# Two-layer transformer decoder with attention, cross-attention and routed expert feed-forward

A Trainium2 kernel in Tile, and a series of changes to it. Each change is traced through the code, then its result is given.

The kernel keeps 2048 tokens as four groups `x[g]` in SBUF and passes them through attention, cross-attention and expert feed-forward stages of two layers. In the last stage `route` scatters every token twice into the DRAM tile `rows`, sorted by expert, with its destination row in column `D` and its weight in column `D + 1`; unused rows hold a copy of `empty`. `l1_ffn` then runs 47 blocks of 128 rows: `load_block` works three blocks ahead on the sync queue, `first` computes the gated hidden layer, and `second`, one block behind, normalises the result and scatters it to `ybuf`. Tile derives semaphores from the tile accesses, `behind` adds synchronised edges from DMAs to earlier DMAs, and `apart` exempts scatters from dependencies among themselves because their rows are distinct. PSUM comes from four one-bank slots of `bank()` and two two-bank slots of `bank2()`.

## The inputs

The reference program's inputs, by name, type and shape:

~~~text
x: float32 [32, 64, 128]
ctx_512: float32 [32, 64, 64]
itok_BxS2xS_0_7: int32 [32, 64, 64]
L0_attn_wq: float32 [128, 128]
L0_attn_bq: float32 [128]
L0_attn_wk: float32 [128, 128]
L0_attn_bk: float32 [128]
L0_attn_wv: float32 [128, 128]
L0_attn_bv: float32 [128]
L0_attn_wo: float32 [128, 128]
L0_attn_bo: float32 [128]
L0_xattn_Wq: float32 [128, 1024]
L0_xattn_Wk: float32 [64, 1024]
L0_xattn_Wv: float32 [64, 1024]
L0_xattn_Wo: float32 [1024, 128]
L0_xattn_bo: float32 [128]
L0_ffn_W1: float32 [128, 32]
L0_ffn_b1: float32 [32]
L0_ffn_W2: float32 [32, 8]
L0_ffn_b2: float32 [8]
L0_ffn_Wa: float32 [8, 128, 512]
L0_ffn_Wb: float32 [8, 512, 128]
L1_attn_Wq: float32 [128, 128]
L1_attn_Wk: float32 [128, 128]
L1_attn_Wv: float32 [128, 128]
L1_attn_Wo: float32 [128, 128]
L1_attn_norm_w: float32 [16]
L1_xattn_proj_in: float32 [8, 256, 128]
L1_xattn_proj_out: float32 [8, 128, 256]
L1_ffn_Wr: float32 [128, 16]
L1_ffn_br: float32 [16]
L1_ffn_W1: float32 [16, 128, 512]
L1_ffn_W3: float32 [16, 128, 512]
L1_ffn_W2: float32 [16, 512, 128]
L1_ffn_gamma: float32 [16, 128]
L1_ffn_beta: float32 [16, 128]
~~~

## The kernel

This version passes the check below. Parts that the changes do not touch are left out, as marked.

~~~python
from contextlib import ExitStack
import concourse.bass as bass
import concourse.tile as tile
from concourse import mybir
from concourse.masks import make_identity
from concourse._compat import with_exitstack
F32 = mybir.dt.float32
I32 = mybir.dt.int32
U32 = mybir.dt.uint32
AF = mybir.ActivationFunctionType
ALU = mybir.AluOpType
AX = mybir.AxisListType
PSUM = bass.MemoryType.PSUM
P = 128
D = 128
B, S = 32, 64
T = B * S
NG = 4
GT = 4
NT = NG * GT
GN = GT * P
EPS = 1e-5
@with_exitstack
def decoder_kernel(ctx: ExitStack, tc: tile.TileContext, a: dict, out: bass.AP):
    nc = tc.nc
    V, A, G, PE = nc.vector, nc.scalar, nc.gpsimd, nc.tensor
    const = ctx.enter_context(tc.tile_pool(name="const", bufs=1))
    small = ctx.enter_context(tc.tile_pool(name="small", bufs=3))
    act = ctx.enter_context(tc.tile_pool(name="act", bufs=2))
    ps1 = ctx.enter_context(tc.tile_pool(name="ps1", bufs=4, space=PSUM))
    ps2 = ctx.enter_context(tc.tile_pool(name="ps2", bufs=2, space=PSUM))
    def bank():
        return ps1.tile([P, 512], F32, tag="b1", name="b1")
    def bank2():
        return ps2.tile([P, 1024], F32, tag="b2", name="b2")
    def v3(ap, n):
        return ap.rearrange("p (a b) -> p a b", a=n)
    def load(name, shape, src, eng=None):
        t = const.tile(shape, F32, tag=name, name=name)
        (eng or nc.sync).dma_start(t, src)
        return t
    def column(name):
        ap = a[name]
        return load(name, [ap.shape[0], 1], ap.unsqueeze(1))
    def bcast(name, eng=None):
        ap = a[name]
        return load(name, [P, ap.shape[0]], ap.partition_broadcast(P), eng)
    x = []
    for g in range(NG):
        xg = const.tile([P, GT, D], F32, tag=f"x{g}", name=f"x{g}")
# ... lines 51 to 74 left out
    gate_i = const.tile([P, NT, 64], I32, tag="gate_i", name="gate_i")
# ... lines 76 to 79 left out
    ident = const.tile([P, P], F32, tag="ident", name="ident")
    make_identity(nc, ident)
    nhalf = const.tile([P, 32], F32, tag="nhalf", name="nhalf")
    G.memset(nhalf, -0.5)
    def keep(ap, pattern, base, mult, op=ALU.is_ge):
        G.affine_select(
            out=ap, in_=ap, compare_op=op, fill=0.0, base=base,
            pattern=pattern, channel_multiplier=mult,
        )
    def block_mask(name, nblk, width, size):
        m = const.tile([P, nblk, width], F32, tag=name, name=name)
        G.memset(m, 1.0)
        keep(m, [[-size, nblk], [0, width]], 0, 1)
        keep(m, [[size, nblk], [0, width]], size - 1, -1)
        return m
# ... lines 95 to 97 left out
    causal = const.tile([P, P], F32, tag="causal", name="causal")
# ... lines 99 to 101 left out
    def before(n):
        m = const.tile([P, n, n], F32, tag=f"before{n}", name=f"before{n}")
        G.memset(m, 1.0)
        keep(m, [[1, n], [-1, n]], 0, 0, ALU.is_gt)
        return m
    before8 = before(8)
    def rsqrt(dst, src, n, scale=1.0):
        G.tensor_scalar(dst, src, scale, EPS, ALU.mult, ALU.add)
        G.tensor_tensor(dst, dst, nhalf[:, :n], ALU.pow)
    def moments(src):
        st = small.tile([P, GT, 6], F32, tag="st", name="st")
        mv = small.tile([P, GT, 2], F32, tag="mv", name="mv")
        for t in range(GT):
            V.bn_stats(st[:, t, :], src[:, t, :])
        for t in range(GT):
            V.bn_aggr(mv[:, t, :], st[:, t, :])
        rs = small.tile([P, GT], F32, tag="rs", name="rs")
        rsqrt(rs, mv[:, :, 1], GT)
        return mv, rs
    def normalised(g):
        mv, rs = moments(x[g])
        xn = act.tile([P, GT, D], F32, tag="xn", name="xn")
        for t in range(GT):
            V.tensor_scalar(
                xn[:, t, :], x[g][:, t, :], mv[:, t, 0:1], rs[:, t : t + 1],
                ALU.subtract, ALU.mult,
            )
        return xn
    def turned(xn, xT=None):
        pt = bank()
        for t in range(GT):
            PE.transpose(pt[:, t * P : (t + 1) * P], xn[:, t, :], ident)
        if xT is None:
            xT = act.tile([P, GN], F32, tag="xT", name="xT", bufs=3)
        A.copy(xT, pt)
        return xT
    def layernorm(g):
        xn = normalised(g)
        return xn, turned(xn)
    background = []
    def advance():
        while background:
            if next(background[0], StopIteration) is StopIteration:
                background.pop(0)
            else:
                return
    def over_tiles(ap, n=GT):
        return ap.unsqueeze(1).to_broadcast([P, n, ap.shape[1]])
    def add_to_x(g, psum):
        V.tensor_tensor(x[g], v3(psum, GT), x[g], ALU.add)
    def softmax_numerator(lg, n, e):
        mx = small.tile([P, n], F32, tag=f"mx{e}", name="mx")
        V.tensor_reduce(mx, lg, AX.X, ALU.max)
        V.tensor_tensor(
            lg, lg, mx.unsqueeze(2).to_broadcast([P, n, e]), ALU.subtract
        )
        A.activation(lg, lg, AF.Exp)
    def top_weights(w, p, n, e, k, below):
# ... lines 160 to 162 left out
        rank = act.tile(shape, F32, tag="rank", name="rank", bufs=1)
        eq = act.tile(shape, F32, tag="eq", name="eq", bufs=1)
# ... lines 165 to 168 left out
        rk = small.tile([P, n, e], F32, tag=f"rk{e}", name="rk")
        V.tensor_reduce(rk, rank, AX.X, ALU.add)
        V.scalar_tensor_tensor(w, rk, k - 0.5, p, ALU.is_lt, ALU.mult)
        tot = small.tile([P, n], F32, tag=f"tot{e}", name="tot")
# ... lines 173 to 176 left out
    def l0_attn():
        with tc.tile_pool(name="la", bufs=2) as la:
            def fm(dst, e, r):
                V.scalar_tensor_tensor(dst, e, 1.0, r, ALU.min, ALU.add)
            def project(g):
# ... lines 182 to 191 left out
                kvb = la.tile([P, GT, 256], F32, tag="kvb", name="kvb")
                V.tensor_tensor(kvb, v3(pkv, GT), over_tiles(l0_bkv), ALU.add)
                qe = la.tile([P, GN], F32, tag="qe", name="qe")
                A.activation(qe, pq, AF.Exp, bias=l0_bq)
                qr = la.tile([P, GN], F32, tag="qr", name="qr")
                A.activation(qr, pq, AF.Relu, bias=l0_bq)
                ke = la.tile([P, GT, D], F32, tag="ke", name="ke")
                A.activation(ke, kvb[:, :, 0:D], AF.Exp)
                kr = la.tile([P, GT, D], F32, tag="kr", name="kr")
                G.tensor_scalar(kr, kvb[:, :, 0:D], 0.0, None, ALU.max)
                va = la.tile([P, GT, D + 1], F32, tag="va0", name="va0")
                G.memset(va[:, :, D : D + 1], 1.0)
                A.copy(va[:, :, 0:D], kvb[:, :, D : 2 * D])
                kf = la.tile([P, GT, D], F32, tag="kf", name="kf")
                fm(kf, ke, kr)
                qf = la.tile([P, GN], F32, tag="qf", name="qf")
                fm(qf, qe, qr)
                return qf, kf, va
            def summed(qf, kf, va):
                kvm = []
                for j in range(2):
# ... lines 213 to 219 left out
                    m = la.tile([P, GT, D + 16], F32, tag=f"kvm{j}", name=f"kvm{j}")
# ... lines 221 to 229 left out
            def attend(g, qf, kvm):
# ... lines 231 to 238 left out
                z = la.tile([P, GT, 16], F32, tag="z", name="z")
                V.tensor_scalar(z, po[:, :, D : D + 16], 1e-6, None, ALU.add)
                V.reciprocal(z, z)
                o = la.tile([P, GT, 16, 8], F32, tag="o0", name="o0")
# ... lines 243 to 248 left out
            def project_out(g, o):
# ... lines 250 to 255 left out
                oT = la.tile([P, GN], F32, tag="oT", name="oT")
# ... lines 257 to 277 left out
    def x0_load(pool):
# ... lines 279 to 283 left out
        ):
            raw0[name] = pool.tile(shape, F32, tag=f"x0_{name}", name=f"x0_{name}")
# ... lines 286 to 291 left out
    def x0_products():
        with tc.tile_pool(name="xp", bufs=1) as xp:
            x0_wq, x0_wk, x0_wv, x0_wo = (raw0[n] for n in ("wq", "wk", "wv", "wo"))
            wqT = xp.tile([P, 8, D], F32, tag="wqT", name="wqT")
            wkT = xp.tile([P, 8, 64], F32, tag="wkT", name="wkT")
            wvT = xp.tile([P, 8, 64], F32, tag="wvT", name="wvT")
# ... lines 298 to 329 left out
    def x0_context(n):
        for h in range(2 * n, 2 * n + 2):
            pt = bank()
            for i in range(4):
                PE.transpose(pt[:, i * P : (i + 1) * P], ctx_km[:, 4 * h + i, :], ident)
            (A.copy if h % 2 else V.tensor_copy)(ctx_mk[:, 4 * h : 4 * h + 4, :], v3(pt, 4))
    def l0_xattn():
        with tc.tile_pool(name="xa", bufs=2) as xa:
            def project(g):
                _, xT = layernorm(g)
                G.tensor_tensor(x[g], x[g], over_tiles(x0_bo), ALU.add)
                qT = xa.tile([P, 8, GN], F32, tag="qT", name="qT")
                for c in range(8):
                    pq = bank()
                    PE.matmul(
                        pq, x0_a[:, c].rearrange("p r k -> p (r k)"), xT, start=True, stop=True
                    )
                    (V.tensor_copy if c % 4 == 3 else A.copy)(qT[:, c, :], pq)
                return qT
            def scores(i, qT):
# ... lines 350 to 359 left out
                mx = small.tile([P, 16], F32, tag="smx", name="smx")
                V.tensor_reduce(mx, ps3, AX.X, ALU.max)
                e = xa.tile([P, 16, 64], F32, tag="e", name="e", bufs=4)
# ... lines 363 to 366 left out
                sm = small.tile([P, 16], F32, tag="ssm", name="ssm")
# ... lines 368 to 373 left out
            def values(i, pr):
                pT = xa.tile([P, 8, P], F32, tag="pT", name="pT")
                uT = xa.tile([P, 8, P], F32, tag="uT", name="uT")
# ... lines 377 to 406 left out
    def down(h, w, nf):
        py = v3(bank(), GT)
        for t in range(GT):
            for c in range(nf):
                PE.matmul(
                    py[:, t, :], h[:, c, t * P : (t + 1) * P], w[:, c, :],
                    start=c == 0, stop=c == nf - 1,
                )
        return py
    def weighted_add(g, py, w, e):
        for t in range(GT):
            xt = x[g][:, t, :]
            i = g * GT + t
            V.scalar_tensor_tensor(
                xt, py[:, t, :], w[:, i, e : e + 1], xt, ALU.mult, ALU.add
            )
    gate = const.tile([P, NT, 8], F32, tag="gate", name="gate")
    RB = B // 2
    ZB = 3
    ZN = (3 * RB - 8) // ZB + 8
    ZS = ZN * ZB
    ET = mybir.EngineType
    IN_RANGE = "made on the chip from sums of zeros and ones"
    zp_pool = tc.tile_pool(name="zp", bufs=2)
    zp = zp_pool.__enter__()
    zx, zacc, ztab, zidx, zzone = [], [], [], [], []
    for r in range(2):
# ... lines 434 to 437 left out
        ):
            lst.append(zp.tile(shape, dt, tag=f"{name}{r}", name=f"{name}{r}", bufs=1))
    in_zone = zp.tile([P, P], F32, tag="in_zone", name="in_zone", bufs=1)
    ahead = zp.tile([P, P], F32, tag="ahead", name="ahead", bufs=1)
    zones_before = zp.tile([P, P], F32, tag="zones_before", name="zones_before", bufs=1)
    places = zp.tile([P, ZS], F32, tag="places", name="places", bufs=1)
    zsteps = zp.tile([P, 6], F32, tag="zsteps", name="zsteps", bufs=1)
    of_pair = zp.tile([P, 2], F32, tag="of_pair", name="of_pair", bufs=1)
    pooled = zp.tile([P, B], F32, tag="pooled", name="pooled", bufs=1)
    xw_pool = tc.tile_pool(name="xw", bufs=1)
    xw = xw_pool.__enter__()
    x0_a = xw.tile([P, 8, 2, 64], F32, tag="x0_a", name="x0_a")
    x0_m = xw.tile([P, 8, D], F32, tag="x0_m", name="x0_m")
    ctx_km = xw.tile([P, B, P], F32, tag="ctx_km", name="ctx_km")
    ctx_mk = xw.tile([P, B, P], F32, tag="ctx_mk", name="ctx_mk")
    zone_routed = set()
    def zone_constants():
# ... lines 455 to 466 left out
        z8 = zp.tile([P, 8], F32, tag="z8", name="z8", bufs=1)
# ... lines 468 to 477 left out
    def zone_in(g):
        r, c = divmod(g, 2)
        xn = normalised(g)
        yield
        xT = turned(xn, zx[r][:, c * GN : (c + 1) * GN])
        G.tensor_tensor(x[g], x[g], xn, ALU.add)
        V.tensor_reduce(pooled[:, 8 * g : 8 * g + 8], v3(xT, 8), AX.X, ALU.add)
        if c == 1:
            yield from zone_route(r)
    def zone_route(r):
        yield
        ph = bank()
        PE.matmul(
            ph[0:32, 0:RB], f0_w1, pooled[:, r * RB : (r + 1) * RB], start=True, stop=True
        )
        h = small.tile([32, RB], F32, tag="rh", name="rh")
        A.activation(h, ph[0:32, 0:RB], AF.Tanh, bias=f0_b1, scale=1.0 / S)
        hr = zp.tile([32, 8, RB], F32, tag="rhr", name="rhr")
        V.tensor_copy(hr, h.unsqueeze(1).to_broadcast([32, 8, RB]))
# ... lines 497 to 499 left out
        lg = zp.tile([P, 1, 8], F32, tag="lg8", name="lg8")
        V.tensor_tensor(lg[:, 0, :], pl[:, 0:8], f0_b2, ALU.add)
        softmax_numerator(lg, 1, 8)
        w8 = zp.tile([P, 1, 8], F32, tag="w8", name="w8")
        rk = top_weights(w8, lg, 1, 8, 3, before8)
        own = hm8.rearrange("p e o -> p (e o)")
        t8 = zp.tile([P, 2, 8], F32, tag="t8", name="t8")
        V.scalar_tensor_tensor(t8[:, 0, :], rk[:, 0, :], 2.5, own, ALU.is_lt, ALU.mult)
        V.tensor_tensor(t8[:, 1, :], w8[:, 0, :], own, ALU.mult)
        sw = zp.tile([P, 2], F32, tag="sw", name="sw")
        V.tensor_reduce(sw, t8, AX.X, ALU.add)
        wrep = zp.tile([P, P], F32, tag="wrep", name="wrep")
# ... lines 512 to 515 left out
        n = zp.tile([P, 1], F32, tag="zn", name="zn")
        V.tensor_copy(n, pn[:, 0:1])
        over = zp.tile([P, 6], F32, tag="zover", name="zover")
        V.tensor_scalar(over, zsteps, n, None, ALU.is_lt)
        nb = zp.tile([P, 1], F32, tag="znb", name="znb")
        V.tensor_reduce(nb, over, AX.X, ALU.add)
# ... lines 522 to 525 left out
        slot = zp.tile([P, 1], F32, tag="zslot", name="zslot")
        V.tensor_copy(slot, pslot[:, 0:1])
        at = zp.tile([P, ZS], F32, tag="zat", name="zat")
# ... lines 529 to 533 left out
        V.tensor_copy(zzone[r], pt[0:1, 128 : 128 + ZS].rearrange("p (k b) -> p k b", b=ZB)[:, :, 0])
        V.tensor_scalar(zidx[r], pt[0:1, 0:ZS], float(RB), None, ALU.add)
        pw = bank()
        PE.matmul(pw[:, 0:ZS], wrep, at, start=True, stop=True)
        V.tensor_copy(ztab[r], pw[:, 0:ZS])
        zone_routed.add(r)
    def l0_ffn():
        with tc.tile_pool(name="f0", bufs=2) as f0:
            gi = f0.tile([P, NT * 64], F32, tag="gi", name="gi", bufs=1)
            G.tensor_copy(gi, gate_i.rearrange("p t k -> p (t k)"))
            def gate_of(e):
                m = f0.tile([P, NT, 64], F32, tag="gm", name="gm")
                V.scalar_tensor_tensor(
                    m.rearrange("p t k -> p (t k)"), gi, float(e),
                    gate_w.rearrange("p t k -> p (t k)"), ALU.is_equal, ALU.mult,
                )
                V.tensor_reduce(gate[:, :, e], m, AX.X, ALU.add)
            def load_weights(r, k):
                z = nc.sync.value_load(zzone[r][0:1, k : k + 1], min_val=0, max_val=7)
                wa = zp.tile([D, 512], F32, tag="wa", name="wa", bufs=3)
                nc.sync.dma_start(
                    wa, a["L0_ffn_Wa"][bass.ds(z, 1)].rearrange("o d f -> (o d) f")
                )
                wb = zp.tile([P, 4, D], F32, tag="wb", name="wb", bufs=3)
                nc.sync.dma_start(
                    wb, a["L0_ffn_Wb"][bass.ds(z, 1)].rearrange("o (c p) d -> p (o c) d", p=P)
                )
                return wa, wb
            def columns(r, k, engine):
                _, v = nc.values_load_multi_w_load_instructions(
                    zidx[r][0:1, ZB * k : ZB * k + ZB], engines=[engine], min_val=0,
                    max_val=RB, skip_runtime_bounds_check_because=IN_RANGE,
                )
                return [bass.ds(i * S, S) for i in v]
            def first(r, k, wa, wb):
                xb = zp.tile([P, ZB, S], F32, tag="xb", name="xb", bufs=3)
                for i, c in enumerate(columns(r, k, ET.Pool)):
                    G.tensor_copy(xb[:, i, :], zx[r][:, c])
                ph = v3(bank2(), 4)
                for c in range(4):
                    PE.matmul(
                        ph[:, c, 0 : ZB * S], wa[:, c * P : (c + 1) * P],
                        xb.rearrange("p i n -> p (i n)"), start=True, stop=True,
                    )
                h = zp.tile([P, 4, ZB * S], F32, tag="zh", name="zh")
                A.activation(h, ph[:, :, 0 : ZB * S], AF.Gelu_apprx_tanh)
                return h
            def second(r, k, h, wa, wb):
                py = bank()[:, 0 : ZB * S]
                for c in range(4):
                    PE.matmul(py, wb[:, c, :], h[:, c, :], start=c == 0, stop=c == 3)
                for i, c in enumerate(columns(r, k, ET.DVE)):
                    to = zacc[r][:, c]
                    p = ZB * k + i
                    V.scalar_tensor_tensor(
                        to, py[:, i * S : (i + 1) * S], ztab[r][:, p : p + 1], to,
                        ALU.mult, ALU.add,
                    )
            def add_round(r):
                for g in range(2 * r, 2 * r + 2):
                    pt = bank()
                    for t in range(GT):
                        c = ((g % 2) * GT + t) * P
                        PE.transpose(pt[:, t * P : (t + 1) * P], zacc[r][:, c : c + P], ident)
                    add_to_x(g, pt)
            while 0 not in zone_routed:
                advance()
            work = [(r, k) for r in range(2) for k in range(ZN)]
            loaded = {i: load_weights(*work[i]) for i in range(2)}
            held = None
            for i, (r, k) in enumerate(work):
                if i + 2 < len(work):
                    while work[i + 2][0] not in zone_routed:
                        advance()
                    loaded[i + 2] = load_weights(*work[i + 2])
                w = loaded.pop(i)
                h = first(r, k, *w)
                if held is not None:
                    second(*held)
                    if held[1] == ZN - 1:
# ... lines 614 to 620 left out
    def l1_attn(following):
        with tc.tile_pool(name="lc", bufs=2) as lc:
            wo_n = lc.tile([D, D], F32, tag="wo_n", name="wo_n", bufs=1)
            V.tensor_scalar(wo_n, l1_woT, l1_nw, None, ALU.mult)
            def project(g):
                _, xT = layernorm(g)
                pq, pk, pv = bank(), bank(), bank()
                PE.matmul(pq, l1_wqT, xT, start=True, stop=True)
                PE.matmul(pk, l1_wkT, xT, start=True, stop=True)
                for t in range(GT):
                    c = slice(t * P, (t + 1) * P)
                    PE.matmul(pv[:, c], xT[:, c], l1_wvT, start=True, stop=True)
                qT = lc.tile([P, GN], F32, tag="qT3", name="qT3")
                A.copy(qT, pq)
                kT = lc.tile([P, GN], F32, tag="kT3", name="kT3")
                A.copy(kT, pk)
                va = lc.tile([P, GT, 8, 17], F32, tag="va", name="va")
# ... lines 638 to 641 left out
            def spread(t, qT):
                c = slice(t * P, (t + 1) * P)
                qx = lc.tile([P, 8, P], F32, tag="qx", name="qx")
                (G if t % 2 else V).tensor_tensor(
                    qx, over_tiles(qT[:, c], 8), hm8.to_broadcast([P, 8, P]), ALU.mult
                )
                return qx
            def score(t, qx, kT):
                c = slice(t * P, (t + 1) * P)
                ps = bank2()
                for h in range(2):
                    PE.matmul(
                        ps[:, h * 512 : (h + 1) * 512], kT[:, c],
                        qx[:, 4 * h : 4 * h + 4, :].rearrange("p h n -> p (h n)"),
                        start=True, stop=True,
                    )
                sT = lc.tile([P, 8, P], F32, tag="sT", name="sT")
                V.tensor_tensor(sT, v3(ps, 8), over_tiles(causal, 8), ALU.mult)
                return sT
            def attend(t, sT, va, on):
                po = v3(bank()[:, 0 : 8 * 17], 8)
                for h in range(8):
                    PE.matmul(po[:, h, :], sT[:, h, :], va[:, t, h, :], start=True, stop=True)
                dn = small.tile([P, 8], F32, tag="dn", name="dn")
                V.tensor_scalar(dn, po[:, :, 16], -1.0, 1.0, ALU.mult, ALU.max)
                V.tensor_tensor(dn, po[:, :, 16], dn, ALU.max)
                V.reciprocal(dn, dn)
                V.tensor_tensor(
                    on[:, t], po[:, :, 0:16], dn.unsqueeze(2).to_broadcast([P, 8, 16]),
                    ALU.mult,
                )
            def rmsnorm(on):
                on3 = on.rearrange("p t h d -> p (t h) d")
                sq = lc.tile([P, 32, 16], F32, tag="sq", name="sq")
                G.tensor_tensor(sq, on3, on3, ALU.mult)
                ss = small.tile([P, 32], F32, tag="ss", name="ss")
                V.tensor_reduce(ss, sq, AX.X, ALU.add)
                rsqrt(ss, ss, 32, 1.0 / 16)
                G.tensor_tensor(on3, on3, ss.unsqueeze(2).to_broadcast([P, 32, 16]), ALU.mult)
            def project_out(g, on):
                pt = bank()
                for t in range(GT):
                    PE.transpose(
                        pt[:, t * P : (t + 1) * P],
                        on[:, t].rearrange("p h d -> p (h d)"), ident,
                    )
                oT = lc.tile([P, GN], F32, tag="oT3", name="oT3")
                A.copy(oT, pt)
                py = bank()
                for t in range(GT):
                    c = slice(t * P, (t + 1) * P)
                    PE.matmul(py[:, c], oT[:, c], wo_n, start=True, stop=True)
                add_to_x(g, py)
            groups, spreads, scored = {}, {}, {}
            for i in range(NT + 5):
                g, t = divmod(i, GT)
                if i < NT:
                    if t == 0:
                        on = lc.tile([P, GT, 8, 16], F32, tag="on", name="on", bufs=3)
                        groups[g] = (*project(g), on)
                    spreads[i] = spread(t, groups[g][0])
                if 0 <= i - 1 < NT:
                    g, t = divmod(i - 1, GT)
                    scored[i - 1] = score(t, spreads.pop(i - 1), groups[g][1])
                if 0 <= i - 2 < NT:
                    g, t = divmod(i - 2, GT)
                    attend(t, scored.pop(i - 2), *groups[g][2:])
                    if t == GT - 1:
                        rmsnorm(groups[g][3])
                if i >= 8 and i % GT == 0:
                    project_out(i // GT - 2, groups[i // GT - 2][3])
                if i == 13 or 16 <= i < NT + 4:
                    next(following)
    def x1_load(x1):
        wi = x1.tile([D, 8, 256], F32, tag="wi", name="wi", bufs=1)
        wo = x1.tile([P, 8, 2, D], F32, tag="wo", name="wo", bufs=1)
        for e in range(8):
            nc.sync.dma_start(wi[:, e, :], a["pinT"][e])
            nc.sync.dma_start(wo[:, e], a["poutT"][e].rearrange("(c p) d -> p c d", p=P))
        return wi, wo
    def l1_xattn(x1, wi, wo, finished):
        xTs = {}
        def first(e, g):
            h = x1.tile([P, 2, GN], F32, tag="h", name="h")
            for c in range(2):
                ph = bank()
                PE.matmul(
                    ph, wi[:, e, c * P : (c + 1) * P], xTs[g], start=True, stop=True
                )
                A.activation(h[:, c, :], ph, AF.Relu)
            return h
        def second(e, g, h):
            weighted_add(g, down(h, wo[:, e], 2), gate, e)
            if e == 7:
                background.append(finished(g))
        held = None
        xn = normalised(0)
        yield
        xTs[0] = turned(xn)
        for g in range(NG):
            for e in range(8):
                if e == (4 if g == 0 else 0) and g + 1 < NG:
                    xn = normalised(g + 1)
                if e == (6 if g == 0 else 2) and g + 1 < NG:
                    xTs[g + 1] = turned(xn)
                h = first(e, g)
                if held is not None:
                    second(*held)
                advance()
# ... lines 751 to 756 left out
    CAP = T
    NB = (2 * T - E5) // P + E5
    RW = D + 2
    SPARE = 2 * T
    dram = ctx.enter_context(
        tc.tile_pool(name="dram", bufs=1, space=bass.MemoryType.DRAM)
    )
    rows = dram.tile([E5 * CAP + NB * P, RW], F32, tag="rows", name="rows")
    ybuf = dram.tile([2 * T + NB * P, D], F32, tag="ybuf", name="ybuf")
    sync_data = mybir.DependencyInfo(
        mybir.DependencyClass.Sync, mybir.DependencyReason.DATA
    )
    def raw(i):
        return getattr(i, "ins", i)
    def behind(i, others):
        for o in others:
            tc.add_manual_dep(raw(i), raw(o).name, sync_data, reason="reads its rows")
    def apart(i, key):
        tc.declare_no_dep(raw(i), group=key, reason="distinct rows")
        tc.add_to_no_dep_group(key, raw(i))
    w16 = const.tile([P, NT, E5], F32, tag="w16", name="w16")
    given = const.tile([P, E5], F32, tag="given", name="given")
    empty = const.tile([P, RW], F32, tag="empty", name="empty")
    iota16 = const.tile([P, E5], F32, tag="iota16", name="iota16")
    dest = const.tile([P, NT, 2], F32, tag="dest", name="dest")
    before_p = const.tile([P, P], F32, tag="before_p", name="before_p")
    ones_p = const.tile([P, P], F32, tag="ones_p", name="ones_p")
    steps = const.tile([P, E5], F32, tag="steps", name="steps")
    blocks = const.tile([1, NB], F32, tag="blocks", name="blocks")
    filled, scattered = [], []
    def l1_ffn_constants():
        G.memset(empty, 0.0)
        G.iota(
            empty[:, D : D + 1], pattern=[[0, 1]], base=SPARE, channel_multiplier=1,
            allow_small_or_imprecise_dtypes=True,
        )
        exact = dict(allow_small_or_imprecise_dtypes=True)
        G.iota(iota16, pattern=[[1, E5]], base=0, channel_multiplier=0, **exact)
        G.iota(given, pattern=[[CAP, E5]], base=0, channel_multiplier=0, **exact)
        G.iota(steps, pattern=[[P, E5]], base=0, channel_multiplier=0, **exact)
        G.iota(blocks, pattern=[[1, NB]], base=0, channel_multiplier=0, **exact)
        G.iota(dest, pattern=[[P, NT], [T, 2]], base=0, channel_multiplier=1, **exact)
        G.memset(ones_p, 1.0)
        G.memset(before_p, 1.0)
        keep(before_p, [[1, P]], 0, -1, ALU.is_gt)
        n = rows.shape[0] // P
        for j in range(0, n, 64):
            m = min(64, n - j)
            filled.append(
                nc.sync.dma_start(
                    rows[j * P : (j + m) * P, :].rearrange("(j p) d -> p j d", p=P),
                    empty.unsqueeze(1).to_broadcast([P, m, RW]),
                )
            )
    def route(g):
        xn = normalised(g)
        yield
        xT = turned(xn)
        yield
        pl = bank()
        for t in range(GT):
            PE.matmul(
                pl[:, 16 * t : 16 * t + 16], xT[:, t * P : (t + 1) * P], f1_wr,
                start=True, stop=True,
            )
        lg = f1.tile([P, GT, E5], F32, tag="lg16", name="lg16")
        V.tensor_tensor(lg, v3(pl[:, 0 : 16 * GT], GT), over_tiles(f1_br), ALU.add)
        softmax_numerator(lg, GT, E5)
        top = f1.tile([P, GT, 8], F32, tag="top", name="top")
        at = f1.tile([P, GT, 8], U32, tag="at", name="at")
# ... lines 827 to 829 left out
        atf = f1.tile([P, GT, 2], F32, tag="atf", name="atf")
        V.tensor_copy(atf, at[:, :, 0:2])
        m = f1.tile([P, 2, GT, E5], F32, tag="m", name="m")
# ... lines 833 to 837 left out
        both = f1.tile([P, GT, E5], F32, tag="both", name="both")
# ... lines 839 to 844 left out
        rank = f1.tile([P, GT, E5], F32, tag="rank16", name="rank16")
# ... lines 846 to 848 left out
        slot = f1.tile([P, GT, 2], F32, tag="slot", name="slot")
        picked = f1.tile([P, 2, GT, E5], F32, tag="picked", name="picked")
# ... lines 851 to 853 left out
        sloti = f1.tile([P, GT, 2], I32, tag="sloti", name="sloti")
        V.tensor_copy(sloti, slot)
        tot = small.tile([P, GT], F32, tag="tot16", name="tot16")
        V.tensor_tensor(tot, top[:, :, 0], top[:, :, 1], ALU.add)
        V.reciprocal(tot, tot)
        xr = f1.tile([P, GT, 2, RW], F32, tag="xr", name="xr")
        tok = slice(g * GT, (g + 1) * GT)
        for k in range(2):
            A.copy(xr[:, :, k, 0:D], xn)
        V.tensor_copy(xr[:, :, :, D], dest[:, tok, :])
        V.tensor_tensor(
            xr[:, :, :, D + 1], top[:, :, 0:2], tot.unsqueeze(2).to_broadcast([P, GT, 2]),
            ALU.mult,
        )
        for t in range(GT):
            for k in range(2):
                i = G.indirect_dma_start(
                    out=rows, out_offset=bass.IndirectOffsetOnAxis(ap=sloti[:, t, k : k + 1], axis=0),
                    in_=xr[:, t, k, :], in_offset=None,
                )
                apart(i, "rows")
                behind(i, filled)
                scattered.append(i)
        wg = w16[:, tok, :]
        for k in range(2):
# ... lines 879 to 883 left out
    def add_betas(g):
        wg = w16[:, g * GT : (g + 1) * GT, :]
        pw = bank()
        for t in range(GT):
            PE.transpose(pw[0:16, t * P : (t + 1) * P], wg[:, t, :], ident)
        wT = f1.tile([16, GN], F32, tag="wT", name="wT")
        A.copy(wT, pw[0:16, :])
        pb = bank()
        for t in range(GT):
            c = slice(t * P, (t + 1) * P)
            PE.matmul(pb[:, c], wT[:, c], f1_beta, start=True, stop=True)
        add_to_x(g, pb)
    def block_table():
        n = f1.tile([1, E5], F32, tag="n", name="n", bufs=1)
        V.scalar_tensor_tensor(n, iota16[0:1], float(-CAP), given[0:1], ALU.mult, ALU.add)
        over = f1.tile([1, E5, E5], F32, tag="over", name="over", bufs=1)
        V.tensor_tensor(
            over, n.unsqueeze(2).to_broadcast([1, E5, E5]),
            steps[0:1].unsqueeze(1).to_broadcast([1, E5, E5]), ALU.is_gt,
        )
        nb = f1.tile([1, E5], F32, tag="nb", name="nb", bufs=1)
        V.tensor_reduce(nb, over, AX.X, ALU.add)
        end = f1.tile([1, E5], F32, tag="end", name="end", bufs=1)
        V.tensor_tensor_scan(end, ones_p[0:1, 0:E5], nb, 0.0, ALU.mult, ALU.add)
        past = f1.tile([1, NB, E5], F32, tag="past", name="past", bufs=1)
        V.tensor_tensor(
            past, blocks.unsqueeze(2).to_broadcast([1, NB, E5]),
            end.unsqueeze(1).to_broadcast([1, NB, E5]), ALU.is_ge,
        )
        tab = f1.tile([1, 2, NB], F32, tag="tab", name="tab", bufs=1)
        V.tensor_reduce(tab[:, 0, :], past, AX.X, ALU.add)
        V.tensor_tensor(past, past, nb.unsqueeze(1).to_broadcast([1, NB, E5]), ALU.mult)
        start = f1.tile([1, NB], F32, tag="start", name="start", bufs=1)
        V.tensor_reduce(start, past, AX.X, ALU.add)
        V.tensor_tensor(start, blocks, start, ALU.subtract)
        V.scalar_tensor_tensor(
            tab[:, 1, :], tab[:, 0, :], float(CAP // P), start, ALU.mult, ALU.add
        )
        V.tensor_scalar(tab[:, 0, :], tab[:, 0, :], float(E5 - 1), None, ALU.min)
        tabi = f1.tile([1, 2, NB], I32, tag="tabi", name="tabi", bufs=1)
        V.tensor_copy(tabi, tab)
        return tabi
    def f2_load(f2):
        w2 = f2.tile([P, E5 * 512], F32, tag="w2", name="w2", bufs=1)
        for e in range(0, E5, 4):
            nc.sync.dma_start(
                w2[:, e * 512 : (e + 4) * 512].rearrange("p (e c d) -> p e c d", e=4, c=4),
                a["L1_ffn_W2"][e : e + 4].rearrange("e (c p) d -> p e c d", p=P),
            )
        gamma = f2.tile([P, E5 * D], F32, tag="gamma", name="gamma", bufs=1)
        nc.sync.dma_start(gamma, a["gamma_row"].partition_broadcast(P))
        return w2, gamma
    def l1_ffn(f2, w2, gamma):
        tabi = block_table()
        written = []
        def load_block(b):
            e = nc.sync.value_load(tabi[0:1, 0, b : b + 1], min_val=0, max_val=E5 - 1)
            r = nc.sync.value_load(
                tabi[0:1, 1, b : b + 1], min_val=0, max_val=rows.shape[0] // P - 1
            )
            xb = f2.tile([P, RW], F32, tag="xb", name="xb", bufs=7)
            behind(nc.sync.dma_start(xb, rows[bass.ds(r * P, P), :]), scattered)
            w1 = f2.tile([D, 512], F32, tag="w1", name="w1", bufs=4)
            nc.sync.dma_start(w1, a["L1_ffn_W1"][bass.ds(e, 1)].rearrange("o d f -> (o d) f"))
            w3 = f2.tile([D, 512], F32, tag="w3", name="w3", bufs=4)
            nc.sync.dma_start(w3, a["L1_ffn_W3"][bass.ds(e, 1)].rearrange("o d f -> (o d) f"))
            return xb, w1, w3
        def expert_of(b, engine):
            _, v = nc.values_load_multi_w_load_instructions(
                tabi[0:1, 0, b : b + 1], engines=[engine], min_val=0, max_val=E5 - 1,
                skip_runtime_bounds_check_because=IN_RANGE,
            )
            return v[0]
        def first(b, xb, w1, w3):
            pt = bank()
            PE.transpose(pt[:, 0:P], xb[:, 0:D], ident)
            xT = f2.tile([P, P], F32, tag="xTb", name="xTb")
            A.copy(xT, pt[:, 0:P])
            ph = bank2()
            for c in range(4):
                cols = slice(c * P, (c + 1) * P)
                PE.matmul(ph[:, cols], w1[:, cols], xT, start=True, stop=True)
            for c in range(4):
                cols = slice(c * P, (c + 1) * P)
                PE.matmul(
                    ph[:, 512 + c * P : 512 + (c + 1) * P], w3[:, cols], xT,
                    start=True, stop=True,
                )
            h = f2.tile([P, 512], F32, tag="h5", name="h5")
            A.activation(h, ph[:, 0:512], AF.Silu)
            V.tensor_tensor(h, ph[:, 512:1024], h, ALU.mult)
            return h
        def second(b, h, xb, w1, w3):
            py = bank()[:, 0:D]
            e = expert_of(b, ET.PE)
            for c in range(4):
                PE.matmul(
                    py, h[:, c * P : (c + 1) * P], w2[:, bass.ds(e * 512 + c * P, P)],
                    start=c == 0, stop=c == 3,
                )
            st = small.tile([P, 6], F32, tag="st5", name="st5")
            mv = small.tile([P, 2], F32, tag="mv5", name="mv5")
            V.bn_stats(st, py)
            V.bn_aggr(mv, st)
            rs = small.tile([P, 1], F32, tag="rs5", name="rs5")
            rsqrt(rs, mv[:, 1:2], 1)
            G.tensor_tensor(rs, rs, xb[:, D + 1 : D + 2], ALU.mult)
            y = f2.tile([P, D], F32, tag="y5", name="y5", bufs=6)
            e = expert_of(b, ET.DVE)
            V.scalar_tensor_tensor(
                y, py, mv[:, 0:1], gamma[:, bass.ds(e * D, D)], ALU.subtract, ALU.mult
            )
            V.tensor_scalar(y, y, rs, None, ALU.mult)
            to = small.tile([P, 1], F32, tag="to", name="to", bufs=6)
            V.tensor_scalar(
                to, xb[:, D : D + 1], SPARE - 0.5, float(b * P), ALU.is_gt, ALU.mult
            )
            toi = small.tile([P, 1], I32, tag="toi", name="toi", bufs=6)
            V.tensor_tensor(toi, to, xb[:, D : D + 1], ALU.add)
            i = G.indirect_dma_start(
                out=ybuf, out_offset=bass.IndirectOffsetOnAxis(ap=toi, axis=0), in_=y,
                in_offset=None,
            )
            apart(i, "ybuf")
            written.append(i)
        held = None
        loaded = {b: load_block(b) for b in range(3)}
        for b in range(NB):
            if b + 3 < NB:
                loaded[b + 3] = load_block(b + 3)
            now = loaded.pop(b)
            h = first(b, *now)
            if held is not None:
                second(*held)
            held = (b, h, *now)
            if b < NG:
                add_betas(b)
        second(*held)
        for g in range(NG):
            for k in range(2):
                y = f2.tile([P, GT, D], F32, tag=f"yk{k}", name=f"yk{k}")
                n = k * T + g * GN
                behind(
                    nc.sync.dma_start(
                        y, ybuf[n : n + GN, :].rearrange("(t p) d -> p t d", p=P)
                    ),
                    written,
# ... lines 1031 to 1035 left out
    with tc.tile_pool(name="xraw", bufs=1) as xraw:
# ... lines 1037 to 1040 left out
    l0_xattn()
    xw_pool.__exit__(None, None, None)
    l0_ffn()
    zp_pool.__exit__(None, None, None)
    with (
        tc.tile_pool(name="f1", bufs=2) as f1,
        tc.tile_pool(name="f2", bufs=2) as f2,
    ):
        with tc.tile_pool(name="x1", bufs=2) as x1:
# ... lines 1050 to 1055 left out
_RAW = [
# ... lines 1057 to 1061 left out
def kernel(**inputs):
# ... lines 1063 to 1068 left out
    arrays.update(
        x=i["x"].reshape(T, D),
        wkv=np.concatenate([i["L0_attn_wk"], i["L0_attn_wv"]], axis=1),
        bkv=np.concatenate([i["L0_attn_bk"], i["L0_attn_bv"]]),
        ctxT=ctx_.transpose(2, 0, 1).reshape(64, T),
# ... lines 1074 to 1079 left out
        L1_nw=np.tile(i["L1_attn_norm_w"], 8).reshape(D, 1),
# ... lines 1081 to 1086 left out
    aps = {
        k[3:]: nc.dram_tensor(k, v.shape, mybir.dt.from_np(v.dtype), kind="ExternalInput").ap()
        for k, v in arrays.items()
    }
    out = nc.dram_tensor("out_dram", (T, D), F32, kind="ExternalOutput").ap()
# ... lines 1092 to 1096 left out
~~~

## The check

Each version is built for the chip and then run in the instruction-level simulator with its race detector on. The run must end, and the outputs must be finite and agree with the reference within bounds. A version can fail by a data race (a PSUM bank conflict among them), a semaphore race, a deadlock, NaN or inf, wrong values, a read of memory that it has not written, or a refusal by the build. The simulator fills memory that was never written with NaN and refuses most reads of bytes that still belong to an earlier tile. Tile gives a tile its slot at its first write; tiles of one tag take their slots in the order in which the code first writes them, while other ready work may be reordered; a deadlock over slots is found when the kernel is built.

## Change 1, to the kernel above

~~~diff
--- before.py
+++ after.py
@@ -757,7 +757,7 @@
     CAP = T
     NB = (2 * T - E5) // P + E5
     RW = D + 2
-    SPARE = 2 * T
+    NOWHERE = 1 << 20
     dram = ctx.enter_context(
         tc.tile_pool(name="dram", bufs=1, space=bass.MemoryType.DRAM)
     )
@@ -779,6 +779,7 @@
     empty = const.tile([P, RW], F32, tag="empty", name="empty")
     iota16 = const.tile([P, E5], F32, tag="iota16", name="iota16")
     dest = const.tile([P, NT, 2], F32, tag="dest", name="dest")
+    spare = const.tile([P, NB], F32, tag="spare", name="spare")
     before_p = const.tile([P, P], F32, tag="before_p", name="before_p")
     ones_p = const.tile([P, P], F32, tag="ones_p", name="ones_p")
     steps = const.tile([P, E5], F32, tag="steps", name="steps")
@@ -786,16 +787,14 @@
     filled, scattered = [], []
     def l1_ffn_constants():
         G.memset(empty, 0.0)
-        G.iota(
-            empty[:, D : D + 1], pattern=[[0, 1]], base=SPARE, channel_multiplier=1,
-            allow_small_or_imprecise_dtypes=True,
-        )
+        G.memset(empty[:, D : D + 1], float(NOWHERE))
         exact = dict(allow_small_or_imprecise_dtypes=True)
         G.iota(iota16, pattern=[[1, E5]], base=0, channel_multiplier=0, **exact)
         G.iota(given, pattern=[[CAP, E5]], base=0, channel_multiplier=0, **exact)
         G.iota(steps, pattern=[[P, E5]], base=0, channel_multiplier=0, **exact)
         G.iota(blocks, pattern=[[1, NB]], base=0, channel_multiplier=0, **exact)
         G.iota(dest, pattern=[[P, NT], [T, 2]], base=0, channel_multiplier=1, **exact)
+        G.iota(spare, pattern=[[P, NB]], base=2 * T, channel_multiplier=1, **exact)
         G.memset(ones_p, 1.0)
         G.memset(before_p, 1.0)
         keep(before_p, [[1, P]], 0, -1, ALU.is_gt)
@@ -954,11 +953,15 @@
                 skip_runtime_bounds_check_because=IN_RANGE,
             )
             return v[0]
-        def first(b, xb, w1, w3):
+        def turned_rows(b, xb, w1, w3):
+            to = xb[:, D : D + 1]
+            V.tensor_scalar(to.bitcast(I32), to, spare[:, b : b + 1], None, ALU.min)
             pt = bank()
             PE.transpose(pt[:, 0:P], xb[:, 0:D], ident)
             xT = f2.tile([P, P], F32, tag="xTb", name="xTb")
             A.copy(xT, pt[:, 0:P])
+            return xT
+        def first(b, xT, xb, w1, w3):
             ph = bank2()
             for c in range(4):
                 cols = slice(c * P, (c + 1) * P)
@@ -994,15 +997,10 @@
                 y, py, mv[:, 0:1], gamma[:, bass.ds(e * D, D)], ALU.subtract, ALU.mult
             )
             V.tensor_scalar(y, y, rs, None, ALU.mult)
-            to = small.tile([P, 1], F32, tag="to", name="to", bufs=6)
-            V.tensor_scalar(
-                to, xb[:, D : D + 1], SPARE - 0.5, float(b * P), ALU.is_gt, ALU.mult
-            )
-            toi = small.tile([P, 1], I32, tag="toi", name="toi", bufs=6)
-            V.tensor_tensor(toi, to, xb[:, D : D + 1], ALU.add)
             i = G.indirect_dma_start(
-                out=ybuf, out_offset=bass.IndirectOffsetOnAxis(ap=toi, axis=0), in_=y,
-                in_offset=None,
+                out=ybuf,
+                out_offset=bass.IndirectOffsetOnAxis(ap=xb[:, D : D + 1].bitcast(I32), axis=0),
+                in_=y, in_offset=None,
             )
             apart(i, "ybuf")
             written.append(i)
@@ -1012,7 +1010,10 @@
             if b + 3 < NB:
                 loaded[b + 3] = load_block(b + 3)
             now = loaded.pop(b)
-            h = first(b, *now)
+            xT = xT_next if b else turned_rows(b, *now)
+            if b + 1 < NB:
+                xT_next = turned_rows(b + 1, *loaded[b + 1])
+            h = first(b, xT, *now)
             if held is not None:
                 second(*held)
             held = (b, h, *now)
~~~

The change marks padding rows with `NOWHERE`, turns column `D` of `xb` into an I32 offset in place with a `min` against `spare`, and turns each block one block ahead in `turned_rows`. Two things are to be checked: whether each row's offset names its own intended row of `ybuf`, and whether the slots of `xb`, `xTb` and `bank()` last until their final readers under the new order.

`G.iota(spare, pattern=[[P, NB]], base=2 * T, channel_multiplier=1, **exact)` gives `spare[p, b]` the number 4096 + 128b + p. NB is 4080 // 128 + 16 = 47, so these numbers run from 4096 to 10111, each once, and `ybuf` has 10112 rows. A routed row carries p + 128t + 2048k from `dest`, at most 4095, which the `min` keeps; a padding row carries 1048576, which the `min` replaces by its spare row. All are exact in F32 and are converted on the I32 write. The transpose reads `xb[:, 0:D]` and the weight is column `D + 1`, so only the scatter reads column `D` afterwards. Its rows are distinct, as `apart` declares.

`load_block(b + 3)` takes the `xb` slot of block b - 4, whose scatter stands in iteration b - 3. With two `xTb` slots, block b + 1 replaces block b - 1, last read in `first` of iteration b - 1. Each `bank()` tile replaces the fourth before it, and its readers stand before the next tile's first write. Every slot wait points backwards in the code, so none closes a circle.

Verdict: it passes the check.

Result: the version passed the check.

## Change 2, on top of change 1

~~~diff
--- before.py
+++ after.py
@@ -771,6 +771,17 @@
     def behind(i, others):
         for o in others:
             tc.add_manual_dep(raw(i), raw(o).name, sync_data, reason="reads its rows")
+    last = {}
+    def in_order(key, i):
+        if key in last:
+            tc.add_manual_dep(
+                raw(i), raw(last[key]).name,
+                mybir.DependencyInfo(
+                    mybir.DependencyClass.NoSync, mybir.DependencyReason.DATA
+                ),
+                reason="order",
+            )
+        last[key] = i
     def apart(i, key):
         tc.declare_no_dep(raw(i), group=key, reason="distinct rows")
         tc.add_to_no_dep_group(key, raw(i))
@@ -955,48 +966,50 @@
             return v[0]
         def turned_rows(b, xb, w1, w3):
             to = xb[:, D : D + 1]
-            V.tensor_scalar(to.bitcast(I32), to, spare[:, b : b + 1], None, ALU.min)
+            in_order(
+                "V5", V.tensor_scalar(to.bitcast(I32), to, spare[:, b : b + 1], None, ALU.min)
+            )
             pt = bank()
-            PE.transpose(pt[:, 0:P], xb[:, 0:D], ident)
+            in_order("PE5", PE.transpose(pt[:, 0:P], xb[:, 0:D], ident))
             xT = f2.tile([P, P], F32, tag="xTb", name="xTb")
             A.copy(xT, pt[:, 0:P])
             return xT
         def first(b, xT, xb, w1, w3):
             ph = bank2()
-            for c in range(4):
-                cols = slice(c * P, (c + 1) * P)
-                PE.matmul(ph[:, cols], w1[:, cols], xT, start=True, stop=True)
-            for c in range(4):
-                cols = slice(c * P, (c + 1) * P)
-                PE.matmul(
-                    ph[:, 512 + c * P : 512 + (c + 1) * P], w3[:, cols], xT,
-                    start=True, stop=True,
-                )
+            for k, w in enumerate((w1, w3)):
+                for c in range(4):
+                    i = PE.matmul(
+                        ph[:, k * 512 + c * P : k * 512 + (c + 1) * P],
+                        w[:, c * P : (c + 1) * P], xT, start=True, stop=True,
+                    )
+                    in_order("PE5", i)
             h = f2.tile([P, 512], F32, tag="h5", name="h5")
             A.activation(h, ph[:, 0:512], AF.Silu)
-            V.tensor_tensor(h, ph[:, 512:1024], h, ALU.mult)
+            in_order("V5", V.tensor_tensor(h, ph[:, 512:1024], h, ALU.mult))
             return h
         def second(b, h, xb, w1, w3):
             py = bank()[:, 0:D]
             e = expert_of(b, ET.PE)
             for c in range(4):
-                PE.matmul(
+                i = PE.matmul(
                     py, h[:, c * P : (c + 1) * P], w2[:, bass.ds(e * 512 + c * P, P)],
                     start=c == 0, stop=c == 3,
                 )
+                in_order("PE5", i)
             st = small.tile([P, 6], F32, tag="st5", name="st5")
             mv = small.tile([P, 2], F32, tag="mv5", name="mv5")
-            V.bn_stats(st, py)
-            V.bn_aggr(mv, st)
+            in_order("V5", V.bn_stats(st, py))
+            in_order("V5", V.bn_aggr(mv, st))
             rs = small.tile([P, 1], F32, tag="rs5", name="rs5")
             rsqrt(rs, mv[:, 1:2], 1)
             G.tensor_tensor(rs, rs, xb[:, D + 1 : D + 2], ALU.mult)
             y = f2.tile([P, D], F32, tag="y5", name="y5", bufs=6)
             e = expert_of(b, ET.DVE)
-            V.scalar_tensor_tensor(
+            i = V.scalar_tensor_tensor(
                 y, py, mv[:, 0:1], gamma[:, bass.ds(e * D, D)], ALU.subtract, ALU.mult
             )
-            V.tensor_scalar(y, y, rs, None, ALU.mult)
+            in_order("V5", i)
+            in_order("V5", V.tensor_scalar(y, y, rs, None, ALU.mult))
             i = G.indirect_dma_start(
                 out=ybuf,
                 out_offset=bass.IndirectOffsetOnAxis(ap=xb[:, D : D + 1].bitcast(I32), axis=0),
~~~

The change adds `in_order` and chains the block loop's PE instructions under `PE5` and its vector instructions under `V5` with NoSync edges. Two things are to be checked: whether dependent neighbours such as `bn_stats` and `bn_aggr` through `st` keep a synchronised dependency beside the NoSync edge, and whether both chains can be met together with the slot order of `bank()`, `bank2()` and `xTb`.

The only method of `tc` that `in_order` calls is `tc.add_manual_dep`, which records one more edge; the call that exempts an instruction is `tc.declare_no_dep`, and `in_order` does not contain it. `V.bn_stats(st, py)` writes `st` and `V.bn_aggr(mv, st)` reads it, so Tile's access history still gives that pair a read-after-write dependency with its wait. The same holds for `y` between `scalar_tensor_tensor` and `tensor_scalar`. The NoSync edge only repeats their order.

`last[key] = i` makes each chain follow the order in which the code creates instructions. In iteration b, from 1 to 45, `PE5` holds the transpose of b + 1, eight matmuls of b, then four of b - 1; `V5` holds the `min` of b + 1, the product of b, then the four vector steps of b - 1. For slots, `xTb` of b + 1 waits for the matmuls of b - 1, `ph` of b waits for the product of b - 2, and each `bank()` tile waits for readers of the fourth tile before it. All of these stand earlier in the code. Chain edges and slot waits all point backwards, so the code's own order meets them together.

Verdict: it passes the check.

Result: the version passed the check.

## Change 3, to the kernel above

~~~diff
--- before.py
+++ after.py
@@ -778,7 +778,7 @@
     given = const.tile([P, E5], F32, tag="given", name="given")
     empty = const.tile([P, RW], F32, tag="empty", name="empty")
     iota16 = const.tile([P, E5], F32, tag="iota16", name="iota16")
-    dest = const.tile([P, NT, 2], F32, tag="dest", name="dest")
+    dest = const.tile([P, NT, 2], I32, tag="dest", name="dest")
     before_p = const.tile([P, P], F32, tag="before_p", name="before_p")
     ones_p = const.tile([P, P], F32, tag="ones_p", name="ones_p")
     steps = const.tile([P, E5], F32, tag="steps", name="steps")
~~~

The change makes the tile `dest`, which holds each token's two destination row numbers, I32 instead of F32. Two things are to be checked: whether `V.tensor_copy(xr[:, :, :, D], dest[:, tok, :])` puts the same F32 numbers into `xr` as before, and whether `G.iota` with `**exact` writes the intended row numbers into an I32 `dest`.

`V.tensor_copy(xr[:, :, :, D], dest[:, tok, :])` now has an I32 source and the same F32 destination. The Trainium skill's page "VectorE: DVE Perf Modes" says that integer operands are converted to FP32, exactly below 2^24. With `pattern=[[P, NT], [T, 2]]`, base 0 and `channel_multiplier=1`, the largest entry is 127 + 128 × 15 + 2048 = 4095, far below 16777216. The kernel already makes this kind of conversion with `V.tensor_copy(atf, at[:, :, 0:2])`, where `at` is U32. So `xr` receives the same F32 numbers, and `second` still compares them with 4095.5.

`G.iota(dest, ...)` generates the integers p + 128t + 2048k, from 0 to 4095. `exact` holds only `allow_small_or_imprecise_dtypes=True`, a permission, and an I32 element holds each of these integers without rounding. The tile keeps its shape `[P, NT, 2]` and its four bytes per element, so its 128 bytes per partition are unchanged. Tile's tracked read-after-write orders the copy behind the iota, and the destination rows stay the intended ones.

Verdict: it passes the check.

Result: the version passed the check.

## Change 4, to the kernel above

~~~diff
--- before.py
+++ after.py
@@ -787,8 +787,8 @@
     def l1_ffn_constants():
         G.memset(empty, 0.0)
         G.iota(
-            empty[:, D : D + 1], pattern=[[0, 1]], base=SPARE, channel_multiplier=1,
-            allow_small_or_imprecise_dtypes=True,
+            empty[:, D : D + 1].bitcast(I32), pattern=[[0, 1]], base=SPARE,
+            channel_multiplier=1,
         )
         exact = dict(allow_small_or_imprecise_dtypes=True)
         G.iota(iota16, pattern=[[1, E5]], base=0, channel_multiplier=0, **exact)
~~~

The change has `G.iota` write column `D` of `empty` through an I32 bitcast instead of as F32. Two things are to be checked: whether `second`, reading `xb[:, D : D + 1]` of a padding row, gets a number from which `toi` names that row's spare row of `ybuf`, and whether the bitcast write stays ordered between `G.memset(empty, 0.0)` and the DMAs in `filled`.

`G.iota(` now stores the integers 4096 + p in column `D` of `empty`; `filled` copies those bytes to `rows`, and a padding row brings them to `xb`. `xb` is F32, so `second` reads the pattern 4096 as about 5.7e-42. The `is_gt` against 4095.5 gives 0, `to` is 0, and `toi` converts the sum to 0. Every padding row is aimed at row 0 of `ybuf`.

The bitcast names bytes of the same tile, so Tile orders the memset, the iota and the DMAs; that place holds.

The 47 blocks read 6016 rows, and `route` placed 4096, so 1920 padding rows lie in at least 15 blocks. Two of these are at most three blocks apart, while `y5` and `toi` have six slots, so no slot wait orders their scatters. `apart(i, "ybuf")` has dropped their write-after-write dependency. Both write row 0 with no wait between, and the Trainium skill's page "DMA: Bandwidth & Descriptors" says that sharing a queue does not order writes. Row 0 also belongs to token 0, so a chip is exposed too.

Verdict: it fails with a data race.

Result: the version failed with a data race.

~~~text
RaceCondition: Single-core race (core 0)
WRITE(ybuf_177) without proper synchronization with prior op WRITE(ybuf_177) that updates DMASW1_49 to 160, but this WRITE only waited on DMASW1_49 >= 144. Both are SDMA packets (numbered per (queue, engine) ring, over the whole run, in the order their producers registered them): prior is packets on SWDGE queue 0 (qPoolDynamic) engines 0,1,2,3,4,5,6,7,8,9,10,11,12,13,14,15 (#73 on engine 0); current is packets on SWDGE queue 0 (qPoolDynamic) engines 0,1,2,3,4,5,6,7,8,9,10,11,12,13,14,15 (#74 on engine 0): the two DMAs spray these bytes over their engines differently (or the simulator does not  [cut]
[cut]
~~~
